# A change to a kernel

A Trainium2 kernel in Tile. Each change is traced through the code before it is run; then its result is given, and at the end why.

## The inputs

The reference program's inputs, by name, type and shape:

~~~text
L0_attn_x: float32 [1, 1024, 256]
L0_attn_Wq: float32 [256, 2048]
L0_attn_Wk: float32 [256, 512]
L0_attn_Wv: float32 [256, 512]
L0_attn_Wo: float32 [2048, 256]
L0_attn_lam: float32 [16]
L0_ffn_gate_w: float32 [704, 256]
L0_ffn_up_w: float32 [704, 256]
L0_ffn_down_w: float32 [256, 704]
L0_ffn_gate_s: float32 [704]
L0_ffn_up_s: float32 [704]
L0_ffn_down_s: float32 [256]
L1_attn_Wq: float32 [256, 2048]
L1_attn_Wk: float32 [256, 2048]
L1_attn_Wv: float32 [256, 2048]
L1_attn_conv_q: float32 [2048, 4]
L1_attn_conv_k: float32 [2048, 4]
L1_attn_conv_v: float32 [2048, 4]
L1_attn_A_log: float32 [1, 1, 16, 1]
L1_attn_Wfa: float32 [256, 128]
L1_attn_Wfb: float32 [128, 2048]
L1_attn_dt_bias: float32 [2048]
L1_attn_Wb: float32 [256, 16]
L1_attn_Wga: float32 [256, 128]
L1_attn_Wgb: float32 [128, 2048]
L1_attn_norm_w: float32 [128]
L1_attn_Wo: float32 [2048, 256]
L1_ffn_lut: float32 [16]
L1_ffn_gate_idx: int32 [688, 256]
L1_ffn_up_idx: int32 [688, 256]
L1_ffn_down_idx: int32 [256, 688]
~~~

## The kernel

This version passes the check below. Parts that the changes do not touch are left out, as marked.

~~~python
from contextlib import ExitStack
import ml_dtypes
import numpy as np
import concourse.bass as bass
import concourse.tile as tile
from concourse import mybir
from concourse._compat import with_exitstack
F32 = mybir.dt.float32
I32 = mybir.dt.int32
BF16 = mybir.dt.bfloat16
AF = mybir.ActivationFunctionType
ALU = mybir.AluOpType
AX = mybir.AxisListType
PSUM = bass.MemoryType.PSUM
P = 128
T = 1024
D = 256
NT = T // P
KC = D // P
PAD = 64
HD = 128
NH = 16
NKV = 4
SUB = 64
I0 = 704
I1 = 688
NI = 6
NLUT = 16
LN_EPS = 1e-5
LEVELS = (1, 2, 4, 8, 16, 32, 64)
NL = len(LEVELS)
HG = 4
BLK = 16
NG = NH // HG
NEG = -1e30
C_GS, C_US, C_DTB, C_CQ = 0, NI, 2 * NI, 2 * NI + NH
C_CK, C_CV = C_CQ + 4 * NH, C_CQ + 8 * NH
N_PP = C_CQ + 12 * NH
B_ALOG, B_LUT, B_NW, B_DS = 0, NH, NH + NLUT, NH + NLUT + HD
N_BC = B_DS + D
K_ID, K_M = 0, P
K_T = P + NL * 64
N_K = K_T + 64
def halves(ap, n):
    return ap.rearrange("p (s two l) -> p s two l", two=2, l=n)
@with_exitstack
def macaron_kernel(ctx, tc, out, a):
    nc = tc.nc
    cpool = ctx.enter_context(tc.tile_pool(name="const", bufs=1))
    xtp = ctx.enter_context(tc.tile_pool(name="xnT", bufs=1))
    x = cpool.tile([P, NT, D], F32, name="x")
# ... lines 52 to 54 left out
    kon = cpool.tile([P, N_K], F32, name="kon")
    nc.sync.dma_start(out=kon, in_=a["konst"])
    pp = cpool.tile([P, N_PP], F32, name="pp")
    nc.sync.dma_start(out=pp, in_=a["perpart"])
    bc = cpool.tile([P, N_BC], F32, name="bc")
    nc.sync.dma_start(out=bc, in_=a["bcast"].partition_broadcast(P))
    ident = kon[:, K_ID : K_ID + P]
    ones = cpool.tile([P, 1], F32, name="ones")
    nc.vector.memset(ones, 1.0)
    w1g = cpool.tile([P, KC, I1], F32, name="w1g")
    w1u = cpool.tile([P, KC, I1], F32, name="w1u")
    w1d = cpool.tile([P, NI, D], F32, name="w1d")
    xnT = xtp.tile([P, KC, PAD + T], F32, name="xnT")
    nc.gpsimd.memset(xnT[:, :, 0:PAD], 0.0)
    def stage_pools(stack):
        pool = lambda name, bufs, **kw: stack.enter_context(
            tc.tile_pool(name=name, bufs=bufs, reuse_waits="tile", **kw)
        )
        return dict(
            ln=pool("ln", 4),
            lnp=pool("lnp", 2, space=PSUM),
            ffh=pool("ffh", 2),
            ffs=pool("ffs", 3),
            ffp=pool("ffp", 2, space=PSUM),
            ffo=pool("ffo", 2, space=PSUM),
        )
    def layernorm(pools, hf):
        lp = pools["ln"]
        mv = lp.tile([P, 4, 2], F32, name="mv")
        for i in range(4):
            st = lp.tile([P, 6], F32, name="st")
            nc.vector.bn_stats(st, x[:, 4 * hf + i, :])
            nc.vector.bn_aggr(mv[:, i, :], st)
        sd = lp.tile([P, 4], F32, name="sd")
        nc.vector.tensor_scalar_add(sd, mv[:, :, 1], LN_EPS)
        nc.scalar.activation(sd, sd, AF.Sqrt)
        rs = lp.tile([P, 4], F32, name="rs")
        nc.vector.reciprocal(rs, sd)
        for i in range(4):
            n = 4 * hf + i
            xn = lp.tile([P, D], F32, name="xn")
# ... lines 96 to 98 left out
            pt = pools["lnp"].tile([P, KC, P], F32, name="pt")
# ... lines 100 to 102 left out
    def ffn(pools, hf, wg, wu, wd, inter, scaled):
        cols = slice(PAD + hf * 512, PAD + (hf + 1) * 512)
        hT = pools["ffh"].tile([P, NI, 512], F32, name="hT")
        for ic in range(NI):
            n = min(P, inter - ic * P)
            cs = slice(ic * P, ic * P + n)
            pg = pools["ffp"].tile([P, 512], F32, name="pg")
            pu = pools["ffp"].tile([P, 512], F32, name="pu")
# ... lines 111 to 115 left out
            sg = pools["ffs"].tile([P, 512], F32, name="sg")
# ... lines 117 to 132 left out
        for i in range(4):
            t = 4 * hf + i
            po = pools["ffo"].tile([P, D], F32, name="po")
# ... lines 136 to 145 left out
    def lut_weights(pool):
        for src, dst in (("gate_idx", w1g), ("up_idx", w1u), ("down_idx", w1d)):
            for c in range(dst.shape[1]):
                for c0 in range(0, dst.shape[2], 512):
                    n = min(512, dst.shape[2] - c0)
                    ix = pool.tile([P, n], I32, name="ix", tag="ix", bufs=2)
                    nc.sync.dma_start(out=ix, in_=a[src][c * P : (c + 1) * P, c0 : c0 + n])
                    acc = dst[:, c, c0 : c0 + n]
                    for k in range(NLUT):
                        lk = bc[:, B_LUT + k : B_LUT + k + 1]
                        to = acc if k == 0 else pool.tile([P, n], F32, name="eq", tag="eq", bufs=3)
# ... lines 157 to 160 left out
    lut = iter(())
    def lut_steps(columns):
        while columns > 0:
            got = next(lut, None)
            if got is None:
                return
            columns -= got
    def attention(wpool):
        win = wpool["win"]
        with tc.tile_pool(name="aqk", reuse_waits="tile", bufs=2) as qp, tc.tile_pool(name="av", reuse_waits="tile", bufs=1
        ) as vp, tc.tile_pool(name="as", reuse_waits="tile", bufs=2) as sp, tc.tile_pool(name="asm", reuse_waits="tile", bufs=4
        ) as small, tc.tile_pool(name="ap", reuse_waits="tile", bufs=2, space=PSUM
        ) as pj, tc.tile_pool(name="asc", reuse_waits="tile", bufs=2, space=PSUM) as psc, tc.tile_pool(name="aout", reuse_waits="tile", bufs=1, space=PSUM
        ) as pao:
            v = vp.tile([P, 2 * NT, NKV * HD], F32, name="v")
            nc.gpsimd.memset(v[0:64, 0, :], 0.0)
            for n in range(NT):
                pv = pj.tile([P, 512], F32, name="pv", tag="pj")
# ... lines 179 to 190 left out
            def rope(dst, w, hcol, hf):
                pr = pj.tile([P, 512], F32, name="pr", tag="pj")
# ... lines 193 to 201 left out
                rot = sp.tile([P, 512], F32, name="rot")
# ... lines 203 to 207 left out
            for g in range(NKV):
                kT = qp.tile([P, PAD + T], F32, name="kT")
                nc.gpsimd.memset(kT[:, 0:PAD], 0.0)
                qTs = []
                for hf in range(2):
                    qT = qp.tile([P, 2, NT, 2, 64], F32, name="qT", bufs=3)
# ... lines 214 to 224 left out
                for n in range(NT):
                    ps = psc.tile([P, 2, 4, P], F32, name="ps")
# ... lines 227 to 248 left out
                    nm = small.tile([P, 8], F32, name="nm")
                    nc.vector.tensor_reduce(nm, ps.rearrange("p s b k -> p (s b) k"), AX.X, ALU.max)
                    nc.vector.tensor_scalar_mul(nm, nm, -(SUB**-0.5))
                    e = sp.tile([P, 2, 4, P], F32, name="e")
                    z = small.tile([P, 2, 4], F32, name="z")
# ... lines 254 to 263 left out
                    lw = small.tile([P, 4], F32, name="lw")
# ... lines 265 to 268 left out
                    d = sp.tile([P, 4, P], F32, name="d")
                    dz = small.tile([P, 4], F32, name="dz")
# ... lines 271 to 282 left out
                    pd = pj.tile([P, 2, 2, P], F32, name="pd", tag="pj")
                    for j in range(4):
                        nc.tensor.transpose(pd[:, j % 2, j // 2, :], d[:, j, :], ident)
                    dT = sp.tile([P, 2, 2, P], F32, name="dT")
                    nc.scalar.copy(dT, pd)
                    pa = pao.tile([P, HG, 2, 64], F32, name="pa")
# ... lines 289 to 296 left out
                    oT = sp.tile([P, HG, P], F32, name="oT")
                    nc.scalar.copy(oT, pa.rearrange("p h r t -> p h (r t)"))
                    po = pao.tile([P, D], F32, name="po")
# ... lines 300 to 309 left out
    with tc.tile_pool(name="w0", bufs=1, side="right") as w0p:
        w0g = w0p.tile([P, KC, I0], F32, name="w0g")
        w0u = w0p.tile([P, KC, I0], F32, name="w0u")
        w0d = w0p.tile([P, NI, D], F32, name="w0d")
# ... lines 314 to 319 left out
        last = I0 - (NI - 1) * P
        nc.sync.dma_start(out=w0d[:last, NI - 1, :], in_=a["down_w"][(NI - 1) * P :, :])
        with tc.tile_pool(name="wa", bufs=1) as wap, tc.tile_pool(
            name="lut", reuse_waits="tile", bufs=1
        ) as lutp:
            wa = {}
            for n, src, wd in (("wv", "aWv", 512), ("wk", "aWk", 512), ("wq", "aWq", 2048)):
                wa[n] = wap.tile([P, KC, wd], F32, name=n)
                nc.sync.dma_start(out=wa[n], in_=a[src].rearrange("(c p) i -> p c i", p=P))
            wa["wo"] = wap.tile([P, NH, D], F32, name="wo")
            nc.sync.dma_start(out=wa["wo"], in_=a["aWo"].rearrange("(h p) d -> p h d", p=P))
            for n in ("cos", "sin"):
                wa[n] = wap.tile([P, T], F32, name=n)
                nc.sync.dma_start(out=wa[n], in_=a[n])
            wa["win"] = wap.tile([P, 2, 512], BF16, name="win")
            nc.sync.dma_start(out=wa["win"], in_=a["win"])
            wa["idb"] = wap.tile([P, P], BF16, name="idb")
            nc.sync.dma_start(out=wa["idb"], in_=a["idb"])
            wa["lam"] = wap.tile([P, NH // 2], F32, name="lam")
# ... lines 339 to 360 left out
        kdw = ctx.enter_context(tc.tile_pool(name="kdw", reuse_waits="tile", bufs=1))
        first = group_weights(nc, kdw, a, 0)
# ... lines 363 to 376 left out
    with ExitStack() as st:
# ... lines 378 to 380 left out
        for hf in range(2):
            ffn(pools, hf, w1g, w1u, w1d, I1, False)
            for n in range(4 * hf, 4 * hf + 4):
                nc.sync.dma_start(out=xo[:, n, :], in_=x[:, n, :])
def right(ap, n):
    return halves(ap, n)[:, :, 1, :]
def left(ap, n):
    return halves(ap, n)[:, :, 0, :]
def group_weights(nc, pool, a, g):
    cs = slice(g * HG * HD, (g + 1) * HG * HD)
    w = {}
    for nm, src in (("k", "dWk"), ("q", "dWq"), ("v", "dWv")):
        w[nm] = pool.tile([P, KC, HG * HD], F32, name=f"w{nm}", bufs=1)
        nc.sync.dma_start(out=w[nm], in_=a[src][:, cs].rearrange("(c p) i -> p c i", p=P))
    for nm, src in (("fb", "dWfb"), ("gb", "dWgb")):
        w[nm] = pool.tile([P, HG * HD], F32, name=f"w{nm}", bufs=1)
        nc.sync.dma_start(out=w[nm], in_=a[src][:, cs])
    w["o"] = pool.tile([P, HG, D], F32, name="wdo", bufs=2)
    nc.sync.dma_start(out=w["o"], in_=a["dWo"][cs, :].rearrange("(h p) d -> p h d", p=P))
    return w
def delta_rule(tc, a, x, xnT, pp, bc, kon, ones, kdw, first):
    nc = tc.nc
    ident = kon[:, K_ID : K_ID + P]
    def over(ap, n):
        return ap.unsqueeze(2).to_broadcast([P, ap.shape[1], n])
    def heads(ap):
        return ap.unsqueeze(1).to_broadcast([P, HG, ap.shape[1]])
    with ExitStack() as ctx:
        cst = ctx.enter_context(tc.tile_pool(name="dc", reuse_waits="tile", bufs=1))
        dram = ctx.enter_context(tc.tile_pool(name="dram", bufs=2, space=bass.MemoryType.DRAM))
        pj = ctx.enter_context(tc.tile_pool(name="dpj", reuse_waits="tile", bufs=2, space=PSUM))
        pmm = ctx.enter_context(tc.tile_pool(name="dpm", reuse_waits="tile", bufs=2, space=PSUM))
        piv = ctx.enter_context(tc.tile_pool(name="dpi", reuse_waits="tile", bufs=2, space=PSUM))
        pst = ctx.enter_context(tc.tile_pool(name="dps", reuse_waits="tile", bufs=2, space=PSUM))
        narrow = ExitStack()
        nar = narrow.enter_context(tc.tile_pool(name="dnar", reuse_waits="tile", bufs=1))
        wfa = nar.tile([P, KC, HD], F32, name="wfa")
        wga = nar.tile([P, KC, HD], F32, name="wga")
        wb = nar.tile([P, KC, NH], F32, name="wb")
        for w, src in ((wfa, "dWfa"), (wga, "dWga"), (wb, "dWb")):
            nc.sync.dma_start(out=w, in_=a[src].rearrange("(c p) i -> p c i", p=P))
        faT = cst.tile([P, T], F32, name="faT")
        gaT = cst.tile([P, T], F32, name="gaT")
        for w, dst in ((wfa, faT), (wga, gaT)):
            for hf in range(2):
                ps = pj.tile([P, 512], F32, name="ps", tag="pj")
# ... lines 427 to 435 left out
        beta = cst.tile([P, NT, NH], F32, name="beta")
        pb = pj.tile([P, NT, NH], F32, name="pb", tag="pj")
# ... lines 438 to 447 left out
        nea = cst.tile([P, NH], F32, name="nea")
# ... lines 449 to 451 left out
        pre = ctx.enter_context(tc.tile_pool(name="dpre", reuse_waits="tile", bufs=2))
        lev = ctx.enter_context(tc.tile_pool(name="dlev", reuse_waits="tile", bufs=2))
        fin = ctx.enter_context(tc.tile_pool(name="dfin", reuse_waits="tile", bufs=2))
        small = ctx.enter_context(tc.tile_pool(name="dsm", reuse_waits="tile", bufs=4))
        blk = ctx.enter_context(tc.tile_pool(name="dblk", reuse_waits="tile", bufs=1))
        turns = []
        for i in range(3):
            turn = {}
            for nm in ("mt16", "mt32"):
                turn[nm] = cst.tile([P, HG, P], F32, name=f"{nm}_{i}")
                nc.gpsimd.memset(turn[nm], 0.0)
            for nm in ("z", "zt"):
                turn[nm] = dram.tile([HG, P, P], F32, name=f"{nm}_{i}", bufs=1)
                nc.sync.dma_start(out=turn[nm].rearrange("h r s -> r h s"), in_=turn["mt16"])
            turns.append(turn)
        vbs = []
        for i in range(2):
            vb = cst.tile([64, 272], F32, name=f"vb{i}")
            nc.gpsimd.memset(vb, 0.0)
            nc.gpsimd.memset(vb[:, 0:256:17], 1.0)
            vbs.append(vb)
        half = cst.tile([P, 8], F32, name="half")
        nc.gpsimd.memset(half, 0.5)
        mhalf = cst.tile([P, HG], F32, name="mhalf")
        nc.gpsimd.memset(mhalf, -0.5)
        def prepare(g, w, pr):
            t0 = pr * 2 * P
            got = {}
            for nm, ccol in (("k", C_CK), ("q", C_CQ), ("v", C_CV)):
                y = pre.tile([P, 2, HG, P], F32, name=nm, bufs={"v": 1, "q": 2, "k": 3}[nm])
                for h in range(HG):
                    ps = pj.tile([P, 512], F32, name="ps", tag="pj")
                    for c in range(KC):
                        nc.tensor.matmul(
                            ps[:, 0 : 2 * P + 3],
                            lhsT=w[nm][:, c, h * HD : (h + 1) * HD],
                            rhs=xnT[:, c, PAD + t0 - 3 : PAD + t0 + 2 * P],
                            start=(c == 0),
# ... lines 490 to 492 left out
                    for i in range(4):
                        col = ccol + (g * HG + h) * 4 + i
                        xi = ps[:, i : i + 2 * P].rearrange("p (c t) -> p c t", t=P)
                        if i == 0:
                            nc.scalar.mul(yh, xi, pp[:, col : col + 1])
                        else:
                            nc.vector.scalar_tensor_tensor(
                                yh, xi, pp[:, col : col + 1], yh, ALU.mult, ALU.add
                            )
                yf = y.rearrange("p c h t -> p (c h t)")
                nc.scalar.activation(yf, yf, AF.Silu)
                got[nm] = y
            pss = pj.tile([P, 2, 2, HG], F32, name="pss", tag="pj")
            for i, nm in enumerate("kq"):
                sq = pre.tile([P, 2, HG, P], F32, name="sq", tag="tmp", bufs=1)
                nc.gpsimd.tensor_mul(sq, got[nm], got[nm])
                for c in range(2):
                    for h in range(HG):
                        nc.tensor.matmul(
                            pss[:, i, c, h : h + 1], lhsT=sq[:, c, h, :], rhs=ones, start=True, stop=True
                        )
            ss = small.tile([P, 2, 2, HG], F32, name="ss")
            nc.vector.tensor_scalar_add(ss, pss, 1e-6)
            cf = small.tile([P, 2, HG], F32, name="cf")
            nc.vector.reciprocal(cf, ss[:, 0])
            nc.vector.tensor_mul(cf, cf, beta[:, 2 * pr : 2 * pr + 2, g * HG : (g + 1) * HG])
            kn = small.tile([P, 2, HG], F32, name="kn")
            nc.gpsimd.tensor_tensor(kn, ss[:, 0], half.rearrange("p (c h) -> p c h", c=2), ALU.pow)
            qe = small.tile([P, 2, HG], F32, name="qe")
            nc.vector.tensor_scalar_mul(qe, ss[:, 1], 1e-6 * HD)
            vs = []
            for c in range(2):
                ptv = pj.tile([P, HG, P], F32, name="ptv", tag="pj")
                for h in range(HG):
                    nc.tensor.transpose(ptv[:, h, :], got["v"][:, c, h, :], ident)
                vt = pre.tile([P, HG, P], F32, name="vt", bufs=4)
                nc.vector.tensor_mul(vt, ptv, over(kn[:, c], P))
                vs.append(vt)
            y = pre.tile([P, 2, HG, P], F32, name="gy", tag="tmp", bufs=1)
            for h in range(HG):
                if h % 2 == 0:
                    pg = pj.tile([P, 2, 2 * P], F32, name="pg", tag="pj")
                nc.tensor.matmul(
                    pg[:, h % 2, :],
                    lhsT=w["fb"][:, h * HD : (h + 1) * HD],
                    rhs=faT[:, t0 : t0 + 2 * P],
                    start=True,
                    stop=True,
                )
                hd = C_DTB + g * HG + h
# ... lines 543 to 548 left out
            e = pre.tile([P, 2, HG, P], F32, name="ge", bufs=1)
# ... lines 550 to 558 left out
            gates = []
            for c in range(2):
                n = 2 * pr + c
                pgo = pj.tile([P, HG, P], F32, name="pgo", tag="pj")
                nc.tensor.matmul(
                    pgo.rearrange("p h t -> p (h t)"),
                    lhsT=gaT[:, n * P : (n + 1) * P],
                    rhs=w["gb"],
                    start=True,
                    stop=True,
                )
                sg = pre.tile([P, HG, P], F32, name="sg", bufs=4)
                nc.scalar.activation(sg, pgo, AF.Sigmoid)
                nc.gpsimd.tensor_mul(sg, sg, heads(bc[:, B_NW : B_NW + HD]))
                gates.append(sg)
            return [
                dict(
                    n=2 * pr + c,
                    w=w,
                    k=got["k"][:, c],
                    q=got["q"][:, c],
                    vs=vs[c],
                    d=e[:, c],
                    cf=cf[:, c],
                    qe=qe[:, c],
                    sg=gates[c],
                )
                for c in range(2)
            ]
        def triangle(u):
            k, q, d = u["k"], u["q"], u["d"]
            flat = lambda t: t.rearrange("p h t -> p (h t)")
            pq = pmm.tile([P, HG, P], F32, name="pq", tag="pm")
            for h in range(HG):
                nc.tensor.matmul(pq[:, h, :], lhsT=k[:, h, :], rhs=q[:, h, :], start=True, stop=True)
            qk = lev.tile([P, HG, P], F32, name="qk", bufs=3)
            nc.vector.tensor_mul(qk, pq, heads(ident))
            kq = lev.tile([P, 2, HG, P], F32, name="kq", bufs=3)
            nc.vector.tensor_mul(kq[:, 0], k, d)
            nc.gpsimd.tensor_mul(kq[:, 1], q, d)
            ml = lev.tile([P, HG, P], F32, name="ml")
            nc.gpsimd.tensor_mul(ml, heads(ident), over(u["cf"], P))
            mt64 = lev.tile([P, HG, 64], F32, name="mt64", bufs=3)
            d = flat(d)
            for i, n in enumerate(LEVELS):
                runs = 64 // n
                pm = pmm.tile([P, HG, 2, 64], F32, name="pm", tag="pm")
                for h in range(HG):
                    nc.tensor.matmul(
                        pm[:, h].rearrange("p b (s l) -> p b s l", l=n),
                        lhsT=k[:, h, :],
                        rhs=kq[:, :, h, :].rearrange("p b (s two l) -> p b s two l", two=2, l=n)[
                            :, :, :, 1, :
                        ],
                        start=True,
                        stop=True,
                    )
                dl, dr = (d.rearrange("p (s two) -> p s two", two=2)[:, :, j] for j in range(2))
                kqr = kq.rearrange("p b h (s two l) -> p b (h s) two l", two=2, l=n)[:, :, :, 1, :]
                nc.vector.tensor_mul(
                    kqr,
                    kqr,
                    dl.unsqueeze(1).unsqueeze(3).to_broadcast([P, 2, HG * runs, n]),
                )
                kl = left(flat(k), n)
                nc.gpsimd.tensor_mul(kl, kl, dr.unsqueeze(2).to_broadcast([P, HG * runs, n]))
                d2 = lev.tile([P, HG * runs], F32, name=f"d{i}", bufs=4 if n == 64 else 2)
                nc.gpsimd.tensor_mul(d2, dl, dr)
                d = d2
                if n == 64:
                    nc.scalar.copy(mt64[0:64], pm[0:64, :, 0, :])
                    nc.scalar.copy(qk[0:64, :, 64:128], pm[0:64, :, 1, :])
                    continue
                mask = kon[:, K_M + i * 64 : K_M + (i + 1) * 64]
                mask4 = heads(mask).rearrange("p h (s l) -> p h s l", l=n)
                pred4 = heads(mask.bitcast(I32)).rearrange("p h (s l) -> p h s l", l=n)
                dst = lambda t: t.rearrange("p h (s two l) -> p h s two l", two=2, l=n)[:, :, :, 1, :]
                src = lambda b: pm[:, :, b, :].rearrange("p h (s l) -> p h s l", l=n)
                if n < BLK:
                    nc.vector.copy_predicated(dst(ml), pred4, src(0))
                else:
                    nc.vector.tensor_mul(dst(u["turn"][f"mt{n}"]), src(0), mask4)
                nc.vector.copy_predicated(dst(qk), pred4, src(1))
            u.update(qk=qk, kt=kq[:, 0], qt=kq[:, 1], d=d, ml=ml, mt64=mt64)
        def blocks(ap):
            return bass.AP(
                tensor=ap.tensor, offset=ap.offset, ap=[[BLK * (P + 1), P // BLK], [P, BLK], [1, BLK]]
            )
        def solve(us, vb):
            xb = blk.tile([64, 272], F32, name="xb")
            for c, u in enumerate(us):
                dm = dram.tile([HG, P, P], F32, name="dm")
                nc.sync.dma_start(out=dm.rearrange("h r s -> r h s"), in_=u["ml"])
                for h in range(HG):
                    q0 = 32 * c + 8 * h
                    nc.sync.dma_start(
                        out=xb[q0 : q0 + 8, 0:256].rearrange("b (i j) -> b i j", j=BLK),
                        in_=blocks(dm[h]),
                    )
            mat = lambda t: t[:, 0:256].rearrange("p (r c) -> p r c", c=BLK)
            two = lambda t: t.rearrange("p (a x) -> p a x", a=2)[:, :, 0:128].rearrange(
                "p a (r c) -> p a r c", c=BLK
            )
            diag = xb[:, 0:256:17]
            nb = blk.tile([64, 272], F32, name="nb")
            nc.vector.scalar_tensor_tensor(
                mat(nb), mat(xb), -1.0, diag.unsqueeze(1).to_broadcast([64, BLK, BLK]), ALU.mult, ALU.mult
            )
            tmp = blk.tile([64, 512], F32, name="tmp")
            v2, n2 = two(vb), two(nb)
            nc.vector.tensor_copy(v2[:, :, 1, 0:1], n2[:, :, 0, 1:2])
            for i in range(2, 8):
                t = tmp[:, 0 : 2 * i * i].rearrange("p (a j r) -> p a j r", a=2, j=i)
                nc.vector.tensor_mul(
                    t,
                    v2[:, :, 0:i, 0:i].rearrange("p a r j -> p a j r"),
                    n2[:, :, 0:i, i].unsqueeze(2).to_broadcast([64, 2, i, i]),
                )
                nc.vector.tensor_reduce(v2[:, :, i, 0:i], t, AX.X, ALU.add)
            vm, nm = mat(vb), mat(nb)
            t = tmp.rearrange("p (s j r) -> p s j r", s=8, j=8)
            low = blk.tile([64, 8, 8], F32, name="low")
            nc.vector.tensor_mul(
                t,
                nm[:, 0:8, 8:16].rearrange("p r s -> p s r").unsqueeze(2).to_broadcast([64, 8, 8, 8]),
                vm[:, 0:8, 0:8].rearrange("p r j -> p j r").unsqueeze(1).to_broadcast([64, 8, 8, 8]),
            )
            nc.vector.tensor_reduce(low, t, AX.X, ALU.add)
            nc.vector.tensor_mul(
                t,
                vm[:, 8:16, 8:16].unsqueeze(2).to_broadcast([64, 8, 8, 8]),
                low.rearrange("p r j -> p j r").unsqueeze(1).to_broadcast([64, 8, 8, 8]),
            )
            nc.vector.tensor_reduce(vm[:, 8:16, 0:8], t, AX.X, ALU.add)
            zb = blk.tile([64, BLK, BLK], F32, name="zb")
            nc.vector.tensor_mul(zb, vm, diag.unsqueeze(1).to_broadcast([64, BLK, BLK]))
            ztb = blk.tile([64, BLK, BLK], F32, name="ztb")
            nc.gpsimd.tensor_mul(
                ztb, vm.rearrange("p i j -> p j i"), diag.unsqueeze(2).to_broadcast([64, BLK, BLK])
            )
            for c, u in enumerate(us):
                for got, to in ((zb, "z"), (ztb, "zt")):
                    full = u["turn"][to]
                    for h in range(HG):
                        q0 = 32 * c + 8 * h
                        nc.sync.dma_start(out=blocks(full[h]), in_=got[q0 : q0 + 8])
                    u[to] = lev.tile([P, HG, P], F32, name=to, bufs=3)
                    nc.sync.dma_start(out=u[to], in_=full.rearrange("h r s -> r h s"))
        def invert(u):
            turn, z, zt = u["turn"], u["z"], u["zt"]
            for n in (16, 32):
                mt = turn[f"mt{n}"]
                pmz = piv.tile([P, HG, P], F32, name="pmz", tag="pi")
                for h in range(HG):
                    nc.tensor.matmul(pmz[:, h, :], lhsT=mt[:, h, :], rhs=z[:, h, :], start=True, stop=True)
                mz = lev.tile([P, HG, P], F32, name="mz")
                nc.scalar.mul(mz, pmz, -1.0)
                dz = piv.tile([P, 2, HG, 64], F32, name="dz", tag="pi")
                for h in range(HG):
                    nc.tensor.matmul(
                        dz[:, 0, h, :].rearrange("p (s l) -> p s l", l=n),
                        lhsT=zt[:, h, :],
                        rhs=left(mz[:, h, :], n),
                        start=True,
                        stop=True,
                    )
                    nc.tensor.matmul(
                        dz[:, 1, h, :].rearrange("p (s l) -> p s l", l=n),
                        lhsT=mz[:, h, :],
                        rhs=right(zt[:, h, :], n),
                        start=True,
                        stop=True,
                    )
                if n == 16:
                    i = LEVELS.index(n)
                    runs4 = lambda ap: ap.rearrange("p h (s l) -> p h s l", l=n)
                    side = lambda t, j: t.rearrange("p h (s two l) -> p h s two l", two=2, l=n)[:, :, :, j, :]
                    pred = lambda c0: runs4(heads(kon[:, c0 : c0 + 64].bitcast(I32)))
                    nc.vector.copy_predicated(side(z, 0), pred(K_T), runs4(dz[:, 0]))
                    nc.vector.copy_predicated(side(zt, 1), pred(K_M + i * 64), runs4(dz[:, 1]))
                else:
                    for j in range(2):
                        lo, hi, c = slice(64 * j, 64 * j + 32), slice(64 * j + 32, 64 * j + 64), slice(32 * j, 32 * j + 32)
                        nc.scalar.copy(z[hi, :, lo], dz[hi, 0, :, c])
                        nc.scalar.copy(zt[lo, :, hi], dz[lo, 1, :, c])
            lo, hi = slice(0, 64), slice(64, 128)
            pmz = piv.tile([P, HG, 64], F32, name="pmz6", tag="pi")
            for h in range(HG):
                nc.tensor.matmul(
                    pmz[hi, h, :], lhsT=u["mt64"][lo, h, :], rhs=z[lo, h, lo], start=True, stop=True
                )
            mz = lev.tile([P, HG, 64], F32, name="mz6", bufs=1)
            nc.scalar.mul(mz[hi], pmz[hi], -1.0)
            dz = piv.tile([P, HG, 64], F32, name="dz6", tag="pi")
            for h in range(HG):
                nc.tensor.matmul(
                    dz[lo, h, :], lhsT=mz[hi, h, :], rhs=zt[hi, h, hi], start=True, stop=True
                )
            nc.scalar.copy(zt[lo, :, hi], dz[lo])
        def advance(u, s):
            qk, kt, qt, ks, d = (u[i] for i in ("qk", "kt", "qt", "k", "d"))
            zt = u["zt"]
            r = vs = u["vs"]
            if s is not None:
                ps = pst.tile([P, HG, P], F32, name="psr", tag="ps")
                for h in range(HG):
                    nc.tensor.matmul(ps[:, h, :], lhsT=kt[:, h, :], rhs=s[:, h, :], start=True, stop=True)
                r = fin.tile([P, HG, P], F32, name="r", bufs=1)
                nc.vector.tensor_sub(r, vs, ps)
            pw = pst.tile([P, HG, P], F32, name="pw", tag="ps")
            for h in range(HG):
                nc.tensor.matmul(pw[:, h, :], lhsT=zt[:, h, :], rhs=r[:, h, :], start=True, stop=True)
            wt = fin.tile([P, HG, P], F32, name="wt")
            nc.scalar.copy(wt, pw)
            new = None
            if u["n"] < NT - 1:
                pk = pst.tile([P, HG, P], F32, name="pk", tag="ps")
                for h in range(HG):
                    nc.tensor.transpose(pk[:, h, :], ks[:, h, :], ident)
                kst = fin.tile([P, HG, P], F32, name="kst", bufs=1)
                nc.scalar.copy(kst, pk)
                pn = pst.tile([P, HG, P], F32, name="pn", tag="ps")
                for h in range(HG):
                    nc.tensor.matmul(pn[:, h, :], lhsT=kst[:, h, :], rhs=wt[:, h, :], start=True, stop=True)
                new = fin.tile([P, HG, P], F32, name="s")
                if s is None:
                    nc.vector.tensor_copy(new, pn)
                else:
                    nc.gpsimd.tensor_mul(new, s, over(d, P))
                    nc.vector.tensor_add(new, new, pn)
            po = pst.tile([P, HG, P], F32, name="pso", tag="ps")
            for h in range(HG):
                if s is not None:
                    nc.tensor.matmul(po[:, h, :], lhsT=qt[:, h, :], rhs=s[:, h, :], start=True, stop=False)
                nc.tensor.matmul(
                    po[:, h, :], lhsT=qk[:, h, :], rhs=wt[:, h, :], start=s is None, stop=True
                )
            o = fin.tile([P, HG, P], F32, name="o")
            nc.scalar.copy(o, po)
            return o, new
        def emit(u, o):
            n = u["n"]
            sq = fin.tile([P, HG, P], F32, name="osq", bufs=1)
            nc.gpsimd.tensor_mul(sq, o, o)
            m = small.tile([P, HG], F32, name="om")
            nc.vector.tensor_reduce(m, sq, AX.X, ALU.add)
            nc.vector.scalar_tensor_tensor(m, m, 1.0 / HD, u["qe"], ALU.mult, ALU.add)
            nc.gpsimd.tensor_tensor(m, m, mhalf, ALU.pow)
            nc.gpsimd.tensor_mul(o, o, over(m, P))
            nc.vector.tensor_mul(o, o, u["sg"])
            pt = pst.tile([P, HG, P], F32, name="pto", tag="ps")
            for h in range(HG):
                nc.tensor.transpose(pt[:, h, :], o[:, h, :], ident)
            oT = fin.tile([P, HG, P], F32, name="oT", bufs=1)
            nc.scalar.copy(oT, pt)
            px = pst.tile([P, D], F32, name="px", tag="ps")
            for h in range(HG):
                nc.tensor.matmul(
                    px, lhsT=oT[:, h, :], rhs=u["w"]["o"][:, h, :], start=(h == 0), stop=(h == HG - 1)
                )
            nc.vector.tensor_add(x[:, n, :], x[:, n, :], px)
        pairs = [(g, pr) for g in range(NG) for pr in range(NT // 2)]
        w, ahead, s = first, [], None
        for i in range(len(pairs) + 1):
            now, ahead = ahead, []
            if i < len(pairs):
                g, pr = pairs[i]
                if g and pr == 0:
                    w = group_weights(nc, kdw, a, g)
                ahead = prepare(g, w, pr)
            for c in range(2):
                if ahead:
                    ahead[c]["turn"] = turns[(2 * i + c) % 3]
                    triangle(ahead[c])
                if now:
                    u = now[c]
                    if u["n"] == 0:
                        s = None
                    invert(u)
                    o, s = advance(u, s)
                    emit(u, o)
            if ahead:
                solve(ahead, vbs[i % 2])
def constants():
    k = np.zeros((P, N_K), np.float32)
    k[:, K_ID : K_ID + P] = np.eye(P)
    p = np.arange(P)
    for i, n in enumerate(LEVELS):
        right = p[(p // n) % 2 == 1]
        left = (p // n) % 2 == 0
        same = (p[:, None] // (2 * n)) == (right[None, :] // (2 * n))
        k[:, K_M + i * 64 : K_M + (i + 1) * 64] = same & left[:, None]
        if n == BLK:
            same = (p[:, None] // (2 * n)) == (p[left][None, :] // (2 * n))
            k[:, K_T : K_T + 64] = same & ~left[:, None]
    row, col = (p % 64)[:, None], p[None, :]
    seen = (col <= row + 64) & (col >= row + 1)
    later = np.where(seen, 0.0, NEG)
    first = np.where(seen & (col >= 64), 0.0, NEG)
    win = np.stack([np.concatenate([first, later] * 2, 1), np.concatenate([later] * 4, 1)], 1)
    inv = (1.0 / np.float32(10000.0) ** (np.arange(0, HD, 2, dtype=np.float32) / HD)).astype(np.float32)
    ang = (np.arange(T, dtype=np.float32)[:, None] * inv[None, :]).astype(np.float32)
    cos, sin = np.cos(ang.astype(np.float64)), np.sin(ang.astype(np.float64))
    cos = np.concatenate([cos, cos], 1).T
    sin = np.concatenate([sin, -sin], 1).T
    bf16 = ml_dtypes.bfloat16
    return k, cos.astype(np.float32), sin.astype(np.float32), win.astype(bf16), np.eye(P).astype(bf16)
def kernel(**inputs):
    import concourse.bacc as bacc
    from concourse.bass_utils import run_bass_kernel_spmd
    v = {k: np.asarray(w) for k, w in inputs.items()}
    def rows(w, n):
        w = np.concatenate([w, np.zeros((n * P - len(w), *w.shape[1:]), w.dtype)])
        return np.ascontiguousarray(np.swapaxes(w.reshape(n, P, *w.shape[1:]), 0, 1)).reshape(P, -1)
# ... lines 873 to 919 left out
    for name, w in arrays.items():
        w = np.ascontiguousarray(w)
        maps[f"in_{name}"] = w
        aps[name] = nc.dram_tensor(
            f"in_{name}", w.shape, mybir.dt.from_np(w.dtype), kind="ExternalInput"
        ).ap()
    out = nc.dram_tensor("out_0", (T, D), F32, kind="ExternalOutput").ap()
# ... lines 927 to 931 left out
~~~

## The check

Each version is built for the chip and then run in the instruction-level simulator with its race detector on. The run must end, and the outputs must be finite and agree with the reference within bounds. A version can fail by a data race, a semaphore race, a deadlock, NaN or inf, wrong values, a read of memory that it has not written, or a refusal by the build. The simulator fills memory that was never written with NaN and refuses most reads of bytes that still belong to an earlier tile. Tile gives a tile its slot at its first write; tiles of one tag take their slots in the order in which the code first writes them, while other ready work may be reordered; a deadlock over slots is found when the kernel is built.

## Change 1, to the kernel above

~~~diff
--- before.py
+++ after.py
@@ -474,7 +474,8 @@
         nc.gpsimd.memset(half, 0.5)
         mhalf = cst.tile([P, HG], F32, name="mhalf")
         nc.gpsimd.memset(mhalf, -0.5)
-        def prepare(g, w, pr):
+        def prepare(us):
+            g, pr, w = us[0]["g"], us[0]["n"] // 2, us[0]["w"]
             t0 = pr * 2 * P
             got = {}
             for nm, ccol in (("k", C_CK), ("q", C_CQ), ("v", C_CV)):
@@ -499,9 +500,13 @@
                             nc.vector.scalar_tensor_tensor(
                                 yh, xi, pp[:, col : col + 1], yh, ALU.mult, ALU.add
                             )
+                    yield
                 yf = y.rearrange("p c h t -> p (c h t)")
                 nc.scalar.activation(yf, yf, AF.Silu)
                 got[nm] = y
+                for c in range(2):
+                    us[c][nm] = y[:, c]
+                yield
             pss = pj.tile([P, 2, 2, HG], F32, name="pss", tag="pj")
             for i, nm in enumerate("kq"):
                 sq = pre.tile([P, 2, HG, P], F32, name="sq", tag="tmp", bufs=1)
@@ -511,6 +516,7 @@
                         nc.tensor.matmul(
                             pss[:, i, c, h : h + 1], lhsT=sq[:, c, h, :], rhs=ones, start=True, stop=True
                         )
+                yield
             ss = small.tile([P, 2, 2, HG], F32, name="ss")
             nc.vector.tensor_scalar_add(ss, pss, 1e-6)
             cf = small.tile([P, 2, HG], F32, name="cf")
@@ -520,14 +526,15 @@
             nc.gpsimd.tensor_tensor(kn, ss[:, 0], half.rearrange("p (c h) -> p c h", c=2), ALU.pow)
             qe = small.tile([P, 2, HG], F32, name="qe")
             nc.vector.tensor_scalar_mul(qe, ss[:, 1], 1e-6 * HD)
-            vs = []
             for c in range(2):
+                us[c].update(cf=cf[:, c], qe=qe[:, c])
                 ptv = pj.tile([P, HG, P], F32, name="ptv", tag="pj")
                 for h in range(HG):
                     nc.tensor.transpose(ptv[:, h, :], got["v"][:, c, h, :], ident)
                 vt = pre.tile([P, HG, P], F32, name="vt", bufs=4)
                 nc.vector.tensor_mul(vt, ptv, over(kn[:, c], P))
-                vs.append(vt)
+                us[c]["vs"] = vt
+                yield
             y = pre.tile([P, 2, HG, P], F32, name="gy", tag="tmp", bufs=1)
             for h in range(HG):
                 if h % 2 == 0:
@@ -546,6 +553,7 @@
                     AF.Identity,
                     bias=pp[:, hd : hd + 1],
                 )
+                yield
             e = pre.tile([P, 2, HG, P], F32, name="ge", bufs=1)
             ef, yf = (t.rearrange("p c h t -> p (c h t)") for t in (e, y))
             nc.scalar.activation(ef, yf, AF.Abs)
@@ -556,7 +564,9 @@
                 nc.scalar.activation(
                     e[:, :, h, :], y[:, :, h, :], AF.Exp, scale=nea[:, g * HG + h : g * HG + h + 1]
                 )
-            gates = []
+            for c in range(2):
+                us[c]["d"] = e[:, c]
+            yield
             for c in range(2):
                 n = 2 * pr + c
                 pgo = pj.tile([P, HG, P], F32, name="pgo", tag="pj")
@@ -570,21 +580,8 @@
                 sg = pre.tile([P, HG, P], F32, name="sg", bufs=4)
                 nc.scalar.activation(sg, pgo, AF.Sigmoid)
                 nc.gpsimd.tensor_mul(sg, sg, heads(bc[:, B_NW : B_NW + HD]))
-                gates.append(sg)
-            return [
-                dict(
-                    n=2 * pr + c,
-                    w=w,
-                    k=got["k"][:, c],
-                    q=got["q"][:, c],
-                    vs=vs[c],
-                    d=e[:, c],
-                    cf=cf[:, c],
-                    qe=qe[:, c],
-                    sg=gates[c],
-                )
-                for c in range(2)
-            ]
+                us[c]["sg"] = sg
+                yield
         def triangle(u):
             k, q, d = u["k"], u["q"], u["d"]
             flat = lambda t: t.rearrange("p h t -> p (h t)")
@@ -598,8 +595,10 @@
             nc.gpsimd.tensor_mul(kq[:, 1], q, d)
             ml = lev.tile([P, HG, P], F32, name="ml")
             nc.gpsimd.tensor_mul(ml, heads(ident), over(u["cf"], P))
-            mt64 = lev.tile([P, HG, 64], F32, name="mt64", bufs=3)
+            mt64 = lev.tile([P, HG, 64], F32, name="mt64", bufs=4)
+            u.update(qk=qk, kt=kq[:, 0], qt=kq[:, 1], ml=ml, mt64=mt64)
             d = flat(d)
+            yield
             for i, n in enumerate(LEVELS):
                 runs = 64 // n
                 pm = pmm.tile([P, HG, 2, 64], F32, name="pm", tag="pm")
@@ -628,6 +627,8 @@
                 if n == 64:
                     nc.scalar.copy(mt64[0:64], pm[0:64, :, 0, :])
                     nc.scalar.copy(qk[0:64, :, 64:128], pm[0:64, :, 1, :])
+                    u["d"] = d
+                    yield
                     continue
                 mask = kon[:, K_M + i * 64 : K_M + (i + 1) * 64]
                 mask4 = heads(mask).rearrange("p h (s l) -> p h s l", l=n)
@@ -639,7 +640,7 @@
                 else:
                     nc.vector.tensor_mul(dst(u["turn"][f"mt{n}"]), src(0), mask4)
                 nc.vector.copy_predicated(dst(qk), pred4, src(1))
-            u.update(qk=qk, kt=kq[:, 0], qt=kq[:, 1], d=d, ml=ml, mt64=mt64)
+                yield
         def blocks(ap):
             return bass.AP(
                 tensor=ap.tensor, offset=ap.offset, ap=[[BLK * (P + 1), P // BLK], [P, BLK], [1, BLK]]
@@ -655,6 +656,7 @@
                         out=xb[q0 : q0 + 8, 0:256].rearrange("b (i j) -> b i j", j=BLK),
                         in_=blocks(dm[h]),
                     )
+            yield
             mat = lambda t: t[:, 0:256].rearrange("p (r c) -> p r c", c=BLK)
             two = lambda t: t.rearrange("p (a x) -> p a x", a=2)[:, :, 0:128].rearrange(
                 "p a (r c) -> p a r c", c=BLK
@@ -664,6 +666,7 @@
             nc.vector.scalar_tensor_tensor(
                 mat(nb), mat(xb), -1.0, diag.unsqueeze(1).to_broadcast([64, BLK, BLK]), ALU.mult, ALU.mult
             )
+            yield
             tmp = blk.tile([64, 512], F32, name="tmp")
             v2, n2 = two(vb), two(nb)
             nc.vector.tensor_copy(v2[:, :, 1, 0:1], n2[:, :, 0, 1:2])
@@ -675,6 +678,7 @@
                     n2[:, :, 0:i, i].unsqueeze(2).to_broadcast([64, 2, i, i]),
                 )
                 nc.vector.tensor_reduce(v2[:, :, i, 0:i], t, AX.X, ALU.add)
+                yield
             vm, nm = mat(vb), mat(nb)
             t = tmp.rearrange("p (s j r) -> p s j r", s=8, j=8)
             low = blk.tile([64, 8, 8], F32, name="low")
@@ -684,12 +688,14 @@
                 vm[:, 0:8, 0:8].rearrange("p r j -> p j r").unsqueeze(1).to_broadcast([64, 8, 8, 8]),
             )
             nc.vector.tensor_reduce(low, t, AX.X, ALU.add)
+            yield
             nc.vector.tensor_mul(
                 t,
                 vm[:, 8:16, 8:16].unsqueeze(2).to_broadcast([64, 8, 8, 8]),
                 low.rearrange("p r j -> p j r").unsqueeze(1).to_broadcast([64, 8, 8, 8]),
             )
             nc.vector.tensor_reduce(vm[:, 8:16, 0:8], t, AX.X, ALU.add)
+            yield
             zb = blk.tile([64, BLK, BLK], F32, name="zb")
             nc.vector.tensor_mul(zb, vm, diag.unsqueeze(1).to_broadcast([64, BLK, BLK]))
             ztb = blk.tile([64, BLK, BLK], F32, name="ztb")
@@ -704,6 +710,7 @@
                         nc.sync.dma_start(out=blocks(full[h]), in_=got[q0 : q0 + 8])
                     u[to] = lev.tile([P, HG, P], F32, name=to, bufs=3)
                     nc.sync.dma_start(out=u[to], in_=full.rearrange("h r s -> r h s"))
+            yield
         def invert(u):
             turn, z, zt = u["turn"], u["z"], u["zt"]
             for n in (16, 32):
@@ -713,6 +720,7 @@
                     nc.tensor.matmul(pmz[:, h, :], lhsT=mt[:, h, :], rhs=z[:, h, :], start=True, stop=True)
                 mz = lev.tile([P, HG, P], F32, name="mz")
                 nc.scalar.mul(mz, pmz, -1.0)
+                yield
                 dz = piv.tile([P, 2, HG, 64], F32, name="dz", tag="pi")
                 for h in range(HG):
                     nc.tensor.matmul(
@@ -741,6 +749,7 @@
                         lo, hi, c = slice(64 * j, 64 * j + 32), slice(64 * j + 32, 64 * j + 64), slice(32 * j, 32 * j + 32)
                         nc.scalar.copy(z[hi, :, lo], dz[hi, 0, :, c])
                         nc.scalar.copy(zt[lo, :, hi], dz[lo, 1, :, c])
+                yield
             lo, hi = slice(0, 64), slice(64, 128)
             pmz = piv.tile([P, HG, 64], F32, name="pmz6", tag="pi")
             for h in range(HG):
@@ -749,13 +758,17 @@
                 )
             mz = lev.tile([P, HG, 64], F32, name="mz6", bufs=1)
             nc.scalar.mul(mz[hi], pmz[hi], -1.0)
+            yield
             dz = piv.tile([P, HG, 64], F32, name="dz6", tag="pi")
             for h in range(HG):
                 nc.tensor.matmul(
                     dz[lo, h, :], lhsT=mz[hi, h, :], rhs=zt[hi, h, hi], start=True, stop=True
                 )
             nc.scalar.copy(zt[lo, :, hi], dz[lo])
-        def advance(u, s):
+            yield
+        state = {}
+        def advance(u):
+            s = state["s"] if u["n"] else None
             qk, kt, qt, ks, d = (u[i] for i in ("qk", "kt", "qt", "k", "d"))
             zt = u["zt"]
             r = vs = u["vs"]
@@ -765,18 +778,20 @@
                     nc.tensor.matmul(ps[:, h, :], lhsT=kt[:, h, :], rhs=s[:, h, :], start=True, stop=True)
                 r = fin.tile([P, HG, P], F32, name="r", bufs=1)
                 nc.vector.tensor_sub(r, vs, ps)
-            pw = pst.tile([P, HG, P], F32, name="pw", tag="ps")
-            for h in range(HG):
-                nc.tensor.matmul(pw[:, h, :], lhsT=zt[:, h, :], rhs=r[:, h, :], start=True, stop=True)
-            wt = fin.tile([P, HG, P], F32, name="wt")
-            nc.scalar.copy(wt, pw)
-            new = None
             if u["n"] < NT - 1:
                 pk = pst.tile([P, HG, P], F32, name="pk", tag="ps")
                 for h in range(HG):
                     nc.tensor.transpose(pk[:, h, :], ks[:, h, :], ident)
                 kst = fin.tile([P, HG, P], F32, name="kst", bufs=1)
                 nc.scalar.copy(kst, pk)
+            yield
+            pw = pst.tile([P, HG, P], F32, name="pw", tag="ps")
+            for h in range(HG):
+                nc.tensor.matmul(pw[:, h, :], lhsT=zt[:, h, :], rhs=r[:, h, :], start=True, stop=True)
+            wt = fin.tile([P, HG, P], F32, name="wt")
+            nc.scalar.copy(wt, pw)
+            yield
+            if u["n"] < NT - 1:
                 pn = pst.tile([P, HG, P], F32, name="pn", tag="ps")
                 for h in range(HG):
                     nc.tensor.matmul(pn[:, h, :], lhsT=kst[:, h, :], rhs=wt[:, h, :], start=True, stop=True)
@@ -786,6 +801,8 @@
                 else:
                     nc.gpsimd.tensor_mul(new, s, over(d, P))
                     nc.vector.tensor_add(new, new, pn)
+                state["s"] = new
+                yield
             po = pst.tile([P, HG, P], F32, name="pso", tag="ps")
             for h in range(HG):
                 if s is not None:
@@ -795,9 +812,10 @@
                 )
             o = fin.tile([P, HG, P], F32, name="o")
             nc.scalar.copy(o, po)
-            return o, new
-        def emit(u, o):
-            n = u["n"]
+            u["o"] = o
+            yield
+        def emit(u):
+            n, o = u["n"], u["o"]
             sq = fin.tile([P, HG, P], F32, name="osq", bufs=1)
             nc.gpsimd.tensor_mul(sq, o, o)
             m = small.tile([P, HG], F32, name="om")
@@ -806,39 +824,70 @@
             nc.gpsimd.tensor_tensor(m, m, mhalf, ALU.pow)
             nc.gpsimd.tensor_mul(o, o, over(m, P))
             nc.vector.tensor_mul(o, o, u["sg"])
+            yield
             pt = pst.tile([P, HG, P], F32, name="pto", tag="ps")
             for h in range(HG):
                 nc.tensor.transpose(pt[:, h, :], o[:, h, :], ident)
             oT = fin.tile([P, HG, P], F32, name="oT", bufs=1)
             nc.scalar.copy(oT, pt)
+            yield
             px = pst.tile([P, D], F32, name="px", tag="ps")
             for h in range(HG):
                 nc.tensor.matmul(
                     px, lhsT=oT[:, h, :], rhs=u["w"]["o"][:, h, :], start=(h == 0), stop=(h == HG - 1)
                 )
             nc.vector.tensor_add(x[:, n, :], x[:, n, :], px)
+            yield
+        def weave(*lanes):
+            todo = []
+            for j, lane in enumerate(lanes):
+                total, k = sum(n for n, _ in lane), 0
+                for n, stage in lane:
+                    for i in range(n):
+                        k += 1
+                        todo.append(((k - 0.5) / total, j, stage, i == n - 1))
+            for _, _, stage, last in sorted(todo, key=lambda t: t[:2]):
+                if stage is not None:
+                    for _ in stage:
+                        if not last:
+                            break
+        def step(stage):
+            next(stage)
+            yield
+        def both(stage, us):
+            for _ in zip(*[stage(u) for u in us]):
+                yield
         pairs = [(g, pr) for g in range(NG) for pr in range(NT // 2)]
-        w, ahead, s = first, [], None
+        begin = len(nc.cur_bb.bb.instructions)
+        w, now, solving = first, None, None
         for i in range(len(pairs) + 1):
-            now, ahead = ahead, []
+            ahead = None
             if i < len(pairs):
                 g, pr = pairs[i]
                 if g and pr == 0:
                     w = group_weights(nc, kdw, a, g)
-                ahead = prepare(g, w, pr)
-            for c in range(2):
-                if ahead:
-                    ahead[c]["turn"] = turns[(2 * i + c) % 3]
-                    triangle(ahead[c])
-                if now:
-                    u = now[c]
-                    if u["n"] == 0:
-                        s = None
-                    invert(u)
-                    o, s = advance(u, s)
-                    emit(u, o)
-            if ahead:
-                solve(ahead, vbs[i % 2])
+                ahead = [dict(g=g, n=2 * pr + c, w=w, turn=turns[(2 * i + c) % len(turns)]) for c in range(2)]
+            weave(
+                *([[(22, prepare(ahead))]] if ahead else []),
+                *([[(10, solving), (2, None), (6, both(invert, now))]] if now else []),
+            )
+            chain = [st for u in now for st in ((4, advance(u)), (3, emit(u)))] if now else []
+            solving = solve(ahead, vbs[i % 2]) if ahead else None
+            weave(
+                *([[(9, both(triangle, ahead))], [(6, None), (1, step(solving)), (3, None)]] if ahead else []),
+                *([chain] if chain else []),
+            )
+            now = ahead
+        order = {}
+        for ins in nc.cur_bb.bb.instructions[begin:]:
+            if ins.engine in order:
+                tc.add_manual_dep(
+                    ins,
+                    order[ins.engine],
+                    mybir.DependencyInfo(mybir.DependencyClass.NoSync, mybir.DependencyReason.DATA),
+                    reason="order",
+                )
+            order[ins.engine] = ins.name
 def constants():
     k = np.zeros((P, N_K), np.float32)
     k[:, K_ID : K_ID + P] = np.eye(P)
~~~

### Trace

1. The hunks in order.
- `prepare` becomes a generator over `us`; `k`, `q`, `v`, `cf`, `qe`, `vs`, `d`, `sg` go into the unit dicts; pools `pre`, `small`, `pj` keep their tags and bufs.
- `triangle` becomes a generator; `mt64` goes from 3 to 4 bufs; `u.update(...)` moves up; `u["d"] = d` is set at level 64.
- `solve` and `invert` get yields only.
- `advance` reads `state["s"]`; the `pk`/`kst` block moves ahead of `pw`; `new` is published through `state`.
- `emit` reads `u["o"]`; yields are added.
- `weave`, `step` and `both` are new; the main loop is rebuilt; a loop of `add_manual_dep` chains each engine's instructions in the order of the block.

2. How do `weave`'s counts meet the yields? Each trip has two weaves, A (prepare against solve and invert) and B (triangle against chain). `prepare` yields 15 + 2 + 2 + 4 + 1 + 2 = 26 times against 22; the last entry runs with `last` true and drains it. `solve` has one step in B, then 10 more yields against 10. `invert` yields 2 + 2 + 1 + 1 = 6 against 6. `triangle` yields 1 + 7 = 8 against 9. `advance` yields 4 (3 for n = 7), `emit` 3. In `both`, `zip` stops at the first exhausted generator, but nothing stands after the last yield of `triangle` or `invert`, so no code is lost.

3. Are names set before they are read? `invert` reads `u["z"]` at its first `next`, entry 13 of 18 in lane two, position 12.5/18 = 0.694; `solving` finishes at entry 10, 9.5/18 = 0.528. In B, `step(solving)` is entry 7 of 10, at 0.65; level 8, the last writer of `ml`, is piece 5 of triangle, at 4.5/9 = 0.5. `u["o"]` is set in advance's last piece, ahead of `emit`. `state["s"]` is written by n = 0 before n = 1 reads it. All names have writers in time.

4. Which tiles in `pre` outlive their slots? `k` (3 bufs) of pair i is written in A(i), last read by `pk` in B(i+1); two are live. `q` is finished in B(i), with 2 bufs. `vt` and `sg` have 4 bufs, two per pair, two pairs live. `ge`, one buf, is last read by the first triangle level in B(i), ahead of A(i+1). These close on `bufs=4`, `{"v": 1, "q": 2, "k": 3}` and the order of the two weaves.

5. The `lev` tags next. `mt64` of pair i is written in B(i) and last read in A(i+1), so two are live against 4. `z` and `zt` (3 bufs each) are written in A(i+1), last read in B(i+1); two are live. The `d` of level 64 has 4 bufs: pair i's are read by `over(d, P)` in B(i+1), while pair i+1's are written; four suffice.

6. Then `qk` and `kq`, both left at `bufs=3`. `qk` of pair i is first written in B(i) and last read by `lhsT=qk[:, h, :]` in advance in B(i+1). How many first writes come before that read? Formerly the sequence was triangle(ahead[0]), invert/advance(now[0]), triangle(ahead[1]), so a third slot was enough. Now `both(triangle, ahead)` runs piece 1 of both units back to back, and piece 1 holds `nc.vector.tensor_mul(qk, pq, heads(ident))`.

7. Trip i = 1, weave B, by numbers. Triangle entries sit at (k−0.5)/9, chain entries at (k−0.5)/14.
- 0.036: advance(u0) piece 1: `pk`, `kst`.
- 0.056: triangle piece 1 of u0', then of u1'.
- 0.107: advance piece 2: `pw`, `wt`.
- 0.167: triangle level 1 of u0', then u1'.
- 0.179: advance piece 3: `pn`.
- 0.25: advance piece 4: `po`, which reads `qk` of u0.

Tiles of tag `qk` by first write are u0 (slot 1), u1 (slot 2), u0' (slot 3) and u1' (slot 1 again). The first write of u1' must wait until u0's `qk` is released, and the release depends on all its accessors, the `po` matmuls at 0.25 among them.

8. Can PE reach those `po` matmuls first? Ready work might be reordered, but the loop `tc.add_manual_dep(ins, order[ins.engine], ...)` ties each instruction to its predecessor on the same engine. On PE, level 1 of u1' (0.167) precedes `po` (0.25). That matmul has `rhs=kq[:, :, h, :]` of u1', whose half 0 is written by `nc.vector.tensor_mul(kq[:, 0], k, d)`, which on VectorE follows the blocked `qk` write. Its `pm` tile, from two slots of tag `pm`, also needs `pq` of u1' released, and the reader of that `pq` is the same blocked write.

9. The cycle then reads: VectorE `qk` of u1' waits for PE `po` of u0; PE `po` follows PE level 1 of u1'; that waits for VectorE `kq` and `qk` of u1'. Could another instance of slot 1 free earlier? u1's `qk` is read later still, by advance(u1), and u0' has only begun. No slot is free. `kq` has the same count: four first writes against 3 slots, with `qt` of u0 read in `po`. Could the pin run the other way? If each edge made the earlier instruction depend on the later one, it would contradict the data dependencies and cycle too.

10. The moved `pk` in advance: `pst` has 2 bufs; for n > 0 the order is psr, pk, pw, pn, pso (for n = 7 without pk and pn), and each tile is drained by the VectorE or ScalarE instruction traced after it, before the second next tile. `kst` (1 buf) is read by `pn` before the next `kst`. In `piv`, two units interleave `pmz`, `pmz`, `dz`, `dz`, each drained within its piece; `mz` with 2 bufs holds one per unit. `mz6`, at 1 buf, is written in piece 5 by u0 and then u1 (`nc.scalar.mul(mz[hi], pmz[hi], -1.0)`), while u0's `dz6` matmul reads it only in piece 6. That is a second cycle of the same kind: ScalarE's write for u1 waits for PE's `dz6` of u0, while PE reaches u0's `dz6` only after u1's `pmz6`, which does not need `mz6`. PE can therefore pass: u1's `pmz6` takes the other `pi` slot, but u0's `dz6` needs only u0's released `pmz6`. This place closes.

11. Weighing: operands and engines are unchanged, and values follow the same data flow. The slot count of `qk` and `kq` against the pinned order fails on the second trip on every schedule, since the pin leaves none other. The forecast is a deadlock over slots found while the kernel is built.

Verdict before the run: it deadlocks (chance of passing: 6 in 100).

### Result

The version deadlocked.

~~~text
DeadlockException: Deadlock detected!
Tile qk_4910 (needed by I-4911, InstTensorTensor from kernel.py::592) is waiting for a slot of tag 'qk' (without tag= or offset=, a tile's tag is its name) of pool 'dlev' (bufs=3); all of that tag's slots are held by qk_4382, qk_4395, qk_4897.
If the tiles on a line above must be live at the same time, raise bufs= for their tag or give some of them another tag.
  line 976, in kernel: with tile.TileContext(nc) as tc:
~~~

## Trying a fix

Steps 7 and 9 found it: qk_4382 and qk_4395 are now's units, qk_4897 the first ahead unit, and qk_4910 (I-4911) the second's, without a slot at bufs=3. `qk` and `kq` need four each; `k` and `q` can pay for them. `mz6`, written twice before its first read, needs two.

~~~diff
--- before.py
+++ after.py
@@ -480,5 +480,5 @@
             got = {}
             for nm, ccol in (("k", C_CK), ("q", C_CQ), ("v", C_CV)):
-                y = pre.tile([P, 2, HG, P], F32, name=nm, bufs={"v": 1, "q": 2, "k": 3}[nm])
+                y = pre.tile([P, 2, HG, P], F32, name=nm, bufs={"v": 1, "q": 1, "k": 2}[nm])
                 for h in range(HG):
                     ps = pj.tile([P, 512], F32, name="ps", tag="pj")
@@ -589,7 +589,7 @@
             for h in range(HG):
                 nc.tensor.matmul(pq[:, h, :], lhsT=k[:, h, :], rhs=q[:, h, :], start=True, stop=True)
-            qk = lev.tile([P, HG, P], F32, name="qk", bufs=3)
+            qk = lev.tile([P, HG, P], F32, name="qk", bufs=4)
             nc.vector.tensor_mul(qk, pq, heads(ident))
-            kq = lev.tile([P, 2, HG, P], F32, name="kq", bufs=3)
+            kq = lev.tile([P, 2, HG, P], F32, name="kq", bufs=4)
             nc.vector.tensor_mul(kq[:, 0], k, d)
             nc.gpsimd.tensor_mul(kq[:, 1], q, d)
@@ -757,5 +757,5 @@
                     pmz[hi, h, :], lhsT=u["mt64"][lo, h, :], rhs=z[lo, h, lo], start=True, stop=True
                 )
-            mz = lev.tile([P, HG, 64], F32, name="mz6", bufs=1)
+            mz = lev.tile([P, HG, 64], F32, name="mz6", bufs=2)
             nc.scalar.mul(mz[hi], pmz[hi], -1.0)
             yield
~~~

Four slots hold both pairs' `qk` and `kq`. Per partition this adds 2048 + 4096 bytes, and `mz6` 1024; the printed tiles leave under 1 KiB. `k` at two and `q` at one return 8192: `q` ends in its own triangle weave, and `k` of pair i ends before pair i+2 is prepared. Every other printed tag closes in program order. What remains is a fault in left-out lines or in the pinned order that the deadlock hid. Chance of passing: 88 in 100.

The patched version passed the check.

The run confirms that the patched version builds and agrees with the reference in the simulator; it was not run on a chip. It cures the fault and keeps the weave and pin. It gives up the spare slots of `k` and `q`.

"`mz6` [...] needs two" is false: by the printed order the first unit's `dz6` waits for no second `mz6`, as step 10 ends. No run tested that hunk alone.

## Why change 1 failed

A first write that finds no free slot waits for the last access to an earlier tile of its tag. It deadlocks when every such access is itself ordered, by the engine chains and the data, behind that write. The chains order each engine alone, so a tag whose last read does not wait for the blocked write, such as `mz6`, can do with fewer slots than the program order of the code suggests. The rule comes from Tile's slot release, which waits for all accessors.

The passing kernel had the same three slots, but traced one triangle, then a whole invert, advance and emit, then the other triangle. The release in between protected it.

On a chip. The build stops while the instructions are being ordered, so no program exists and nothing reaches a chip.

The trace in hindsight. The forecast was right, by the right cause. Steps 6 to 8 decided it; the positions 0.056, 0.167 and 0.25 and the four `qk` tiles recount correctly.

Step 5 is false for `z` in "last read in B(i+1)": `z` is last read by the `pmz6` matmuls of `invert` in A(i+1), and only `zt` is read in B(i+1). Its count of two live tiles holds.

Step 9 is false in "with `qt` of u0 read in `po`": in trip 1 that unit has n = 0, so `s` is None and the `qt` matmul is skipped. `kq` runs short only from trip i = 2, where n = 2 reads `qt`. Step 11 repeats the slip in "The slot count of `qk` and `kq`": on the second trip the count fails for `qk` alone.

Step 10 is false in "a second cycle of the same kind": `dz6` of the first unit does not wait for the second unit's `mz6`, as the step's own ending finds. The patched version gives `mz6` two slots, so its run does not test one slot there.

To carry over. When a weave starts two units of a stage together while the previous two are still in use, and a chain fixes each engine's order, count first writes per tag against `bufs` and find the last read that frees a slot. Where the count exceeds `bufs`, the build deadlocks only if that read is ordered behind the waiting write. Check conditional reads for the first unit separately.
